# A change to a kernel

A Trainium2 kernel in Tile for eight cores. Each change is traced through the code before it is run; then its result is given, and at the end why.

## The inputs

From the reference program:

~~~python
kernel_name = 'mk_adaln_d1_jaxref_r8_272dc4'
~~~

The reference program's inputs, by name, type and shape, before any split over the cores:

~~~text
L0_attn_x: bfloat16 [8, 256, 256]
L0_attn_rms1_w: bfloat16 [256]
L0_attn_rms2_w: bfloat16 [256]
L0_attn_Wq: bfloat16 [256, 1536]
L0_attn_Wk: bfloat16 [256, 1536]
L0_attn_Wv: bfloat16 [256, 3072]
L0_attn_Wa: bfloat16 [256, 32]
L0_attn_Wb: bfloat16 [256, 32]
L0_attn_Wg: bfloat16 [256, 3072]
L0_attn_dt_bias: bfloat16 [32]
L0_attn_A_log: bfloat16 [32]
L0_attn_conv_q_w: bfloat16 [1536, 4]
L0_attn_conv_k_w: bfloat16 [1536, 4]
L0_attn_conv_v_w: bfloat16 [3072, 4]
L0_attn_gnorm_w: bfloat16 [96]
L0_attn_Wo: bfloat16 [3072, 256]
L0_attn_W1: bfloat16 [256, 704]
L0_attn_W3: bfloat16 [256, 704]
L0_attn_W2: bfloat16 [704, 256]
L0_ffn_gate_w: bfloat16 [256, 8]
L0_ffn_w1: bfloat16 [8, 256, 128]
L0_ffn_b1: bfloat16 [8, 128]
L0_ffn_w2: bfloat16 [8, 128, 256]
L0_ffn_b2: bfloat16 [8, 256]
L0_ffn_shared_w1: bfloat16 [256, 256]
L0_ffn_shared_b1: bfloat16 [256]
L0_ffn_shared_w2: bfloat16 [256, 256]
L0_ffn_shared_b2: bfloat16 [256]
L0_c: bfloat16 [8, 256]
L0_wmod: bfloat16 [256, 1536]
~~~

## The kernel

This version passes the check below. Parts that the changes do not touch are left out, as marked.

~~~python
from contextlib import ExitStack
from concourse import bass, mybir
F32 = mybir.dt.float32
BF = mybir.dt.bfloat16
I32 = mybir.dt.int32
AF = mybir.ActivationFunctionType
ALU = mybir.AluOpType
AX = mybir.AxisListType
CORES = ("core_a", "core_b", "hbm")
T, D = 256, 256
H, DK, DV = 32, 48, 96
NG, GH = 8, 4
INTER = 704
RMS_EPS = 1e-5
L2_EPS = 1e-6
LN_EPS = 1e-5
def input_shard_spec():
    return {
        "L0_attn_x": (CORES, None, None),
        "L0_c": (CORES, None),
    }
def kernel(tc, ins, outs):
    nc = tc.nc
    out = outs[0][:, :, :]
    ins = {k: v[tuple(slice(None) for _ in v.shape)] for k, v in ins.items()}
    es = ExitStack()
    with es:
        const = es.enter_context(tc.tile_pool(name="const", bufs=1))
        work = es.enter_context(tc.tile_pool(name="work", bufs=2))
        grp = es.enter_context(tc.tile_pool(name="grp", bufs=1))
        rot = es.enter_context(tc.tile_pool(name="rot", bufs=3))
        psum = es.enter_context(tc.tile_pool(name="psum", bufs=2, space=bass.MemoryType.PSUM))
        _body(tc, nc, ins, out, const, work, grp, rot, psum)
def _body(tc, nc, ins, out, const, work, grp, rot, psum):
    NOSYNC = mybir.DependencyInfo(mybir.DependencyClass.NoSync, mybir.DependencyReason.DATA)
    V, S, G, PE = nc.vector, nc.scalar, nc.gpsimd, nc.tensor
    class Bank:
        def __init__(self, shape, dtype=F32, tag="d", bufs=4):
            self.t = psum.tile(shape, dtype, name="ps_" + tag, tag=tag, bufs=bufs)
            self.last = None
        def mm(self, o, lhsT, rhs, start=True, stop=True):
            i = PE.matmul(o, lhsT=lhsT, rhs=rhs, start=start, stop=stop, skip_group_check=True)
            self._chain(i)
        def tr(self, o, in_, ident):
            self._chain(PE.transpose(o, in_, ident))
        def _chain(self, i):
            if self.last is not None:
                tc.add_manual_dep(i.ins, self.last, NOSYNC, reason="bank order")
            self.last = i.ins.name
    def rsqrt(x, n, tag):
        y = work.tile([128, n], F32, name=tag + "y", tag=f"rsy{n}")
        t = work.tile([128, n], F32, name=tag + "t", tag=f"rst{n}")
        V.tensor_scalar(y[:].bitcast(I32), x.bitcast(I32), -0.5, 1597463007.0, ALU.mult, ALU.add)
        for it in range(3):
            V.tensor_tensor(t[:], x, y[:], ALU.mult)
            V.scalar_tensor_tensor(t[:], t[:], -0.5, y[:], ALU.mult, ALU.mult)
            V.scalar_tensor_tensor(x if it == 2 else y[:], t[:], 1.5, y[:], ALU.add, ALU.mult)
    def bc(ap, shape):
        return ap.to_broadcast(shape)
    xt = const.tile([128, 2, 256], BF, name="xt")
    nc.sync.dma_start(out=xt[:], in_=ins["L0_attn_x"][0].rearrange("(a p) d -> p a d", p=128))
    ct = const.tile([128, 2], BF, name="ct")
    nc.sync.dma_start(out=ct[:], in_=ins["L0_c"][0].rearrange("(k p) -> p k", p=128))
    wmod = grp.tile([128, 2, 1536], BF, name="wmod", tag="wmod", bufs=1)
    wmod_d = ins["L0_wmod"].rearrange("(k p) n -> p k n", p=128)
    nc.sync.dma_start(out=wmod[:, :, 0:512], in_=wmod_d[:, :, 0:512])
    nc.sync.dma_start(out=wmod[:, :, 512:1536], in_=wmod_d[:, :, 512:1536])
    wab = const.tile([128, 2, 64], BF, name="wab")
    nc.sync.dma_start(out=wab[:, :, 0:32], in_=ins["L0_attn_Wa"].rearrange("(k p) n -> p k n", p=128))
    nc.sync.dma_start(out=wab[:, :, 32:64], in_=ins["L0_attn_Wb"].rearrange("(k p) n -> p k n", p=128))
    rms1 = const.tile([128, 2], BF, name="rms1")
    nc.sync.dma_start(out=rms1[:], in_=ins["L0_attn_rms1_w"].rearrange("(k p) -> p k", p=128))
    cwqk_in = const.tile([16, 2, 2, 192], BF, name="cwqk_in")
    nc.sync.dma_start(out=cwqk_in[:, 0], in_=ins["L0_attn_conv_k_w"].rearrange("(h r c) k -> h r (c k)", r=2, c=DK))
    nc.sync.dma_start(out=cwqk_in[:, 1], in_=ins["L0_attn_conv_q_w"].rearrange("(h r c) k -> h r (c k)", r=2, c=DK))
    cwv_in = const.tile([24, 512], BF, name="cwv_in")
    nc.sync.dma_start(out=cwv_in[:], in_=ins["L0_attn_conv_v_w"].rearrange("(i p) k -> i (p k)", p=128))
    dtb = const.tile([128, 32], BF, name="dtb")
    nc.sync.dma_start(out=dtb[:], in_=bc(ins["L0_attn_dt_bias"].unsqueeze(0), [128, 32]))
    alog = const.tile([128, 32], BF, name="alog")
    nc.sync.dma_start(out=alog[:], in_=bc(ins["L0_attn_A_log"].unsqueeze(0), [128, 32]))
# ... lines 82 to 85 left out
    def group_weights(g):
        wqk = grp.tile([128, 2, 2, 4, 2, 64], BF, name="wqk", bufs=2)
        st = grp.tile([128, 2, 2, 384], BF, name="wst", bufs=1)
        nc.sync.dma_start(out=st[:, 0], in_=wk_d[:, :, g * 384:(g + 1) * 384])
        nc.sync.dma_start(out=st[:, 1], in_=wq_d[:, :, g * 384:(g + 1) * 384])
        V.memset(wqk[:, :, :, :, :, 48:64], 0.0)
        for w in range(2):
            for k in range(2):
                V.tensor_copy(out=wqk[:, k, w, :, :, 0:48], in_=st[:, w, k].rearrange("p (h r c) -> p h r c", r=2, c=DK))
        wv = grp.tile([128, 2, 768], BF, name="wv", bufs=2)
        wg = grp.tile([128, 2, 768], BF, name="wg", bufs=2)
        nc.sync.dma_start(out=wv[:], in_=wv_d[:, :, g * 768:(g + 1) * 768])
        nc.sync.dma_start(out=wg[:], in_=wg_d[:, :, g * 768:(g + 1) * 768])
        return wqk, wv, wg
    gw = {0: group_weights(0), 1: group_weights(1)}
    wo = const.tile([128, 24, 256], BF, name="wo")
    wo_d = ins["L0_attn_Wo"].rearrange("(i p) n -> p i n", p=128)
    for i in range(2):
        nc.sync.dma_start(out=wo[:, i * 12:(i + 1) * 12], in_=wo_d[:, i * 12:(i + 1) * 12])
    gnw = const.tile([128, 3], BF, name="gnw")
    gn_d = ins["L0_attn_gnorm_w"].unsqueeze(1)
    for i, p0, p1, c0 in ((0, 0, 96, 0), (0, 96, 128, 0), (1, 0, 64, 32), (1, 64, 128, 0), (2, 0, 32, 64), (2, 32, 128, 0)):
        nc.sync.dma_start(out=gnw[p0:p1, i:i + 1], in_=gn_d[c0:c0 + p1 - p0])
    rms2 = const.tile([128, 2], BF, name="rms2")
    nc.sync.dma_start(out=rms2[:], in_=ins["L0_attn_rms2_w"].rearrange("(k p) -> p k", p=128))
    ones = const.tile([128, 128], BF, name="ones")
    V.memset(ones[:], 1.0)
    ident = const.tile([128, 128], BF, name="ident")
    G.affine_select(out=ident[:], in_=ones[:], pattern=[[1, 128]], compare_op=ALU.is_equal, fill=0.0, base=0, channel_multiplier=-1)
    triu = const.tile([128, 128], BF, name="triu")
    G.affine_select(out=triu[:], in_=ones[:], pattern=[[1, 128]], compare_op=ALU.is_ge, fill=0.0, base=0, channel_multiplier=-1)
    sfx = const.tile([128, 128], BF, name="sfx")
    G.affine_select(out=sfx[:], in_=ones[:], pattern=[[-1, 128]], compare_op=ALU.is_ge, fill=0.0, base=-1, channel_multiplier=1)
    blk1 = const.tile([128, 2], BF, name="blk1")
    V.memset(blk1[:], 0.0)
    V.memset(blk1[0:64, 0:1], 1.0)
    V.memset(blk1[64:128, 1:2], 1.0)
    neg = const.tile([128, 4, 128], BF, name="neg")
    V.memset(neg[:], 0.0)
    G.affine_select(out=neg[:], in_=neg[:], pattern=[[0, 4], [1, 128]], compare_op=ALU.is_ge, fill=-30000.0, base=0, channel_multiplier=-1)
    hsel = const.tile([4, 2, 128], BF, name="hsel")
    V.memset(hsel[:], 1.0)
    G.affine_select(out=hsel[:].rearrange("p a (r c) -> p (a r) c", r=2), in_=hsel[:].rearrange("p a (r c) -> p (a r) c", r=2),
                    pattern=[[1, 4], [0, 64]], compare_op=ALU.is_equal, fill=0.0, base=0, channel_multiplier=-1)
    wmask = const.tile([128, 7, 64], BF, name="wmask")
    V.memset(wmask[:], -1.0)
    for n in range(7):
        wm = wmask[:, n].rearrange("p (a b) -> p a b", b=1 << n)
        G.affine_select(out=wm, in_=wm, pattern=[[-(2 << n), 64 >> n], [0, 1 << n]], compare_op=ALU.is_ge, fill=0.0, base=-(1 << n), channel_multiplier=1)
        G.affine_select(out=wm, in_=wm, pattern=[[2 << n, 64 >> n], [0, 1 << n]], compare_op=ALU.is_ge, fill=0.0, base=(2 << n) - 1, channel_multiplier=-1)
    Wbuf = [[const.tile([128, 8, 128], BF, name=f"Wn{i}_{n}") for n in range(7)] for i in range(2)]
    for i in range(2):
        for n in range(7):
            G.memset(Wbuf[i][n][:].bitcast(F32), 0.0)
    dsel = const.tile([96, 32], BF, name="dsel")
    for i in range(3):
        G.affine_select(out=dsel[32 * i:32 * i + 32], in_=ones[32 * i:32 * i + 32, 0:32], pattern=[[1, 32]], compare_op=ALU.is_equal, fill=0.0, base=0, channel_multiplier=-1)
    dL = [const.tile([128, 128], BF, name=f"dL{c}") for c in range(2)]
    dR = [const.tile([128, 32, 128], BF, name=f"dR{c}", tag=f"dR{c}") for c in range(2)]
    for c in range(2):
        S.copy(out=dR[c][0:96], in_=bc(dsel[:].unsqueeze(2), [96, 32, 128]))
        V.memset(dL[c][96:128], 1.0)
    cps = Bank([128, 2, 4, 16], BF)
    cwqk = const.tile([128, 16, 2, 4], BF, name="cwqk")
    V.memset(cwqk[:], 0.0)
    for w in range(2):
        for r in range(2):
            v = cwqk_in[:, w, r].rearrange("h (c k) -> h c k", k=4)
            for k in range(4):
                cps.tr(cps.t[r * 64:r * 64 + 48, w, k], v[:, :, k], ident[0:16, 0:16])
    for r in range(2):
        V.tensor_copy(out=cwqk[r * 64:r * 64 + 48], in_=cps.t[r * 64:r * 64 + 48].rearrange("p w k h -> p h w k"))
    cps = Bank([128, 4, 24], BF)
    cwv = const.tile([128, 24, 4], BF, name="cwv")
    v = cwv_in[:].rearrange("i (c k) -> i c k", k=4)
    for k in range(4):
        cps.tr(cps.t[:, k], v[:, :, k], ident[0:24, 0:24])
    V.tensor_copy(out=cwv[:], in_=cps.t[:].rearrange("p k i -> p i k"))
    cth = work.tile([128, 2], F32, name="cth")
    S.activation(cth[:], ct[:], AF.Tanh, scale=0.5)
    V.tensor_scalar(cth[:], cth[:], 0.5, 0.5, ALU.mult, ALU.add)
    cs = work.tile([128, 2], F32, name="cs")
    V.tensor_tensor(cs[:], cth[:], ct[:], ALU.mult)
    csb = const.tile([128, 2, 128], BF, name="csb")
    V.tensor_copy(out=csb[:], in_=bc(cs[:].unsqueeze(2), [128, 2, 128]))
    mod = const.tile([128, 6, 256], F32, name="mod")
    def mod_part(i):
        b = Bank([128, 512])
        for k in range(2):
            b.mm(b.t[:], csb[:, k], wmod[:, k, i * 512:(i + 1) * 512], start=k == 0, stop=k == 1)
        V.tensor_copy(out=mod[:, 2 * i:2 * i + 2], in_=b.t[:].rearrange("p (a d) -> p a d", a=2))
    def one_plus(i):
        V.tensor_scalar(mod[:, i], mod[:, i], 1.0, None, ALU.add)
    def clamp(i):
        both = work.tile([128, 2, 256], F32, name="clamp", tag="h2", bufs=1)
        a, s = both[:, 0], both[:, 1]
        V.scalar_tensor_tensor(a, mod[:, i], -1.0, mod[:, i], ALU.mult, ALU.max)
        V.tensor_scalar(a, a, 0.25, None, ALU.max)
        V.tensor_scalar(s, mod[:, i], 0.0, 2.0, ALU.is_ge, ALU.mult)
        V.tensor_scalar(s, s, -1.0, None, ALU.add)
        V.tensor_tensor(mod[:, i], a, s, ALU.mult)
    mod_part(0)
    one_plus(1)
    def ln_stats(src, tagp):
        st = work.tile([128, 6], F32, name=tagp + "st")
        V.bn_stats(out=st[:], in_=src)
        mv = work.tile([128, 2], F32, name=tagp + "mv")
        V.bn_aggr(out=mv[:], in_=st[:])
        return mv
    def layernorm_mod(dst, src, scale_i, shift_i, tagp):
        mv = ln_stats(src, tagp)
        rs = work.tile([128, 1], F32, name=tagp + "rs")
        V.tensor_scalar(rs[:], mv[:, 1:2], LN_EPS, None, ALU.add)
        rsqrt(rs[:], 1, tagp)
        V.tensor_scalar(dst, src, mv[:, 0:1], rs[:], ALU.subtract, ALU.mult)
        V.tensor_tensor(dst, dst, mod[:, scale_i], ALU.mult)
        V.tensor_tensor(dst, dst, mod[:, shift_i], ALU.add)
    def rms_scale(src, tagp):
        mv = ln_stats(src, tagp)
        ms = work.tile([128, 1], F32, name=tagp + "ms")
        V.tensor_tensor(ms[:], mv[:, 0:1], mv[:, 0:1], ALU.mult)
        V.tensor_tensor(ms[:], ms[:], mv[:, 1:2], ALU.add)
        V.tensor_scalar(ms[:], ms[:], RMS_EPS, None, ALU.add)
        rsqrt(ms[:], 1, tagp)
        return ms
    def transposed(dst, src, wcol):
        for k in range(2):
            b = Bank([128, 256], BF)
            for c in range(2):
                b.tr(b.t[:, c * 128:(c + 1) * 128], src[:, c, k * 128:(k + 1) * 128], ident[:])
            if wcol is None:
                V.tensor_copy(out=dst[:, k], in_=b.t[:])
            else:
                V.tensor_scalar(dst[:, k], b.t[:], wcol[:, k:k + 1], None, ALU.mult)
    h = const.tile([128, 2, 256], F32, name="h", tag="h")
    hr = work.tile([128, 2, 256], BF, name="hr", tag="ff", bufs=1)
    for c in range(2):
        layernorm_mod(h[:, c], xt[:, c], 1, 0, "ln1")
        ms = rms_scale(h[:, c], "r1")
        V.tensor_scalar(hr[:, c], h[:, c], ms[:], None, ALU.mult)
    hT = const.tile([128, 2, 256], BF, name="hT")
    rms1f = const.tile([128, 2], F32, name="rms1f")
    V.tensor_copy(out=rms1f[:], in_=rms1[:])
    rms2f = const.tile([128, 2], F32, name="rms2f")
    V.tensor_copy(out=rms2f[:], in_=rms2[:])
    transposed(hT, hr, rms1f)
    bab = Bank([128, 2, 64])
    for c in range(2):
        for k in range(2):
            bab.mm(bab.t[:, c], hT[:, k, c * 128:(c + 1) * 128], wab[:, k], start=k == 0, stop=k == 1)
    sp = work.tile([128, 2, 32], F32, name="sp")
    V.tensor_tensor(sp[:], bab.t[:, :, 0:32], bc(dtb[:].unsqueeze(1), [128, 2, 32]), ALU.add)
    beta = const.tile([128, 2, 32], F32, name="beta")
    S.activation(beta[:], bab.t[:, :, 32:64], AF.Tanh, scale=0.5)
    V.tensor_scalar(beta[:], beta[:], 0.5, 0.5, ALU.mult, ALU.add)
    S.activation(sp[:], sp[:], AF.Softplus)
    ea = work.tile([128, 32], F32, name="ea")
    S.activation(ea[:], alog[:], AF.Exp)
    gg = work.tile([128, 2, 32], F32, name="gg")
    V.tensor_tensor(gg[:], sp[:], bc(ea[:].unsqueeze(1), [128, 2, 32]), ALU.mult)
    V.tensor_scalar(gg[:], gg[:], -1.0, -88.0, ALU.mult, ALU.max)
    gp = const.tile([128, 2, 3, 32], BF, name="gp")
    gres = work.tile([128, 2, 32], F32, name="gres")
    V.tensor_copy(out=gp[:, :, 0], in_=gg[:])
    V.tensor_tensor(gres[:], gg[:], gp[:, :, 0], ALU.subtract)
    V.tensor_copy(out=gp[:, :, 1], in_=gres[:])
    V.tensor_tensor(gres[:], gres[:], gp[:, :, 1], ALU.subtract)
    V.tensor_copy(out=gp[:, :, 2], in_=gres[:])
    E = const.tile([128, 32, 2, 128], BF, name="E", tag="E")
# ... lines 255 to 259 left out
    ecum = const.tile([128, 2, 32], F32, name="ecum")
    S.activation(ecum[:], bcum.t[:], AF.Exp)
    for c in range(2):
        bG = Bank([96, 128])
        g3 = work.tile([128, 3, 3, 32], BF, name="g3")
        V.tensor_copy(out=g3[:], in_=bc(gp[:, c].unsqueeze(2), [128, 3, 3, 32]))
        for i in range(3):
            bG.mm(bG.t[:], g3[:, i].rearrange("p a h -> p (a h)"), triu[:], start=i == 0, stop=i == 2)
        par = work.tile([96, 128], BF, name="gpart", bufs=1)
        r1 = work.tile([96, 128], F32, name="gr1", bufs=1)
        V.tensor_copy(out=par[:], in_=bG.t[:])
        V.tensor_tensor(r1[:], bG.t[:], par[:], ALU.subtract)
        mid = work.tile([96, 128], BF, name="gmid", bufs=1)
        V.tensor_copy(out=mid[:], in_=r1[:])
        V.tensor_copy(out=par[32:64], in_=mid[32:64])
        V.tensor_tensor(r1[64:96], r1[64:96], mid[64:96], ALU.subtract)
        V.tensor_copy(out=par[64:96], in_=r1[64:96])
# ... lines 277 to 279 left out
    for g in range(NG):
        for c in range(2):
            for h0 in (g * GH,):
                b = Bank([128, 4, 128])
                b.mm(b.t[:], dL[c][0:99], dR[c][0:99, h0:h0 + 4], start=True, stop=False)
                b.mm(b.t[:], ident[:], neg[:], start=False, stop=True)
                S.activation(E[:, h0:h0 + 4, c], b.t[:], AF.Exp)
    w13 = const.tile([128, 2, 2, INTER], BF, name="w13", tag="dR0")
    nc.sync.dma_start(out=w13[:, 0], in_=ins["L0_attn_W1"].rearrange("(k p) n -> p k n", p=128))
    nc.sync.dma_start(out=w13[:, 1], in_=ins["L0_attn_W3"].rearrange("(k p) n -> p k n", p=128))
    gwt = const.tile([128, 2, 8], BF, name="gwt")
    nc.sync.dma_start(out=gwt[:], in_=ins["L0_ffn_gate_w"].rearrange("(k p) n -> p k n", p=128))
    late1 = const.tile([128, 4096], BF, name="late1", tag="dR1")
# ... lines 293 to 299 left out
    b1in = const.tile([10, 128], BF, name="b1in")
    nc.sync.dma_start(out=b1in[0:8], in_=ins["L0_ffn_b1"][:, :])
    nc.sync.dma_start(out=b1in[8:10], in_=ins["L0_ffn_shared_b1"].rearrange("(e n) -> e n", n=128))
    b2 = const.tile([8, 256], BF, name="b2")
    nc.sync.dma_start(out=b2[:], in_=ins["L0_ffn_b2"][:, :])
    sb2 = const.tile([1, 256], BF, name="sb2")
    nc.sync.dma_start(out=sb2[:], in_=ins["L0_ffn_shared_b2"].unsqueeze(0))
    gnf = const.tile([128, 3], F32, name="gnf")
    V.tensor_copy(out=gnf[:], in_=gnw[:])
    wov = wo[:].rearrange("p (a i) n -> p a i n", i=3)
    for i in range(3):
        V.tensor_scalar(wov[:, :, i], wov[:, :, i], gnf[:, i:i + 1], None, ALU.mult)
    NPB = 4
    pbuf = [const.tile([128, 2, 259], BF, name=f"pbuf{i}") for i in range(NPB)]
    for p in pbuf:
        V.memset(p[:, :, 0:3], 0.0)
    pcnt = [0]
    def next_p():
        pcnt[0] += 1
        return pbuf[pcnt[0] % NPB]
    oacc = const.tile([128, 2, 256], F32, name="oacc")
    st = [dict() for _ in range(NG)]
    def conv(g):
        me = st[g]
        if g % 2 == 0:
            me["w"] = gw.pop(g // 2)
            if g // 2 + 2 < NG // 2:
                gw[g // 2 + 2] = group_weights(g // 2 + 2)
        else:
            me["w"] = st[g - 1]["w"]
        wqk, wv, wg = me["w"]
        kq = me["kq"] = grp.tile([128, 2, 8, 128], BF, name="kq", tag="kq", bufs=3)
        bss = Bank([128, 2, 4, 2], tag="s", bufs=1)
        for hl in range(2):
            hp = g * 2 + hl
            wl = (g % 2) * 2 + hl
            dg = rot.tile([128, 8, 128], BF, name="dgqk", tag="dgqk", bufs=2)
# ... lines 337 to 349 left out
            sq = rot.tile([128, 4, 128], BF, name="sq", bufs=2)
# ... lines 351 to 354 left out
        vt = me["vt"] = grp.tile([128, 2, 384], BF, name="vt", bufs=3)
        gt = me["gt"] = grp.tile([128, 2, 384], BF, name="gt", bufs=3)
        o0 = (g % 2) * 384
        ps, dvs = [], []
        for j in range(3):
            dv = rot.tile([128, 4, 128], BF, name="dgv", tag="dgv", bufs=4)
# ... lines 361 to 372 left out
        hs = slice(g * GH, (g + 1) * GH)
        rk = grp.tile([128, 2, 2, 2], F32, name="rk", bufs=2)
        V.tensor_scalar(rk[:], bss.t[:, :, 0:2].rearrange("p h c r -> p c h r"), L2_EPS, None, ALU.add)
        epsq = me["epsq"] = grp.tile([128, 2, 4], F32, name="epsq", bufs=3)
        V.tensor_scalar(epsq[:].rearrange("p c (h r) -> p c h r", r=2), bss.t[:, :, 2:4].rearrange("p h c r -> p c h r"),
                        L2_EPS, float(DK) * RMS_EPS, ALU.add, ALU.mult)
        rsqrt(rk[:].rearrange("p c h r -> p (c h r)"), 8, "rk")
        rkf = rk[:].rearrange("p c h r -> p c (h r)")
        brk = grp.tile([128, 2, 4], F32, name="brk", bufs=2)
        V.tensor_tensor(brk[:], beta[:, :, hs], rkf, ALU.mult)
        st2 = grp.tile([128, 4, 4], BF, name="st2", bufs=2)
        V.tensor_tensor(st2[:, 0:2], brk[:], rkf, ALU.mult)
        V.tensor_tensor(st2[:, 2], st2[:, 1], ecum[:, 1, hs], ALU.mult)
        V.tensor_copy(out=st2[:, 3], in_=ecum[:, 1, hs])
# ... lines 387 to 398 left out
        st2T = grp.tile([4, 4, 128], BF, name="st2T", bufs=2)
        V.tensor_copy(out=st2T[:], in_=bst.t[:])
# ... lines 401 to 411 left out
        yield
    def delta(g):
        me = st[g]
        kq, vt, gt, epsq = me["kq"], me["vt"], me["gt"], me["epsq"]
        hs = slice(g * GH, (g + 1) * GH)
        X = grp.tile([128, 8, 128], BF, name="X", bufs=2)
        Y = grp.tile([128, 8, 128], BF, name="Y", bufs=2)
        idv = ident[:].rearrange("p (a w) -> p a w", w=2)
        id0, id1 = (bc(idv[:, :, w].unsqueeze(1), [128, 8, 64]) for w in range(2))
        G.tensor_copy(out=X[:, :, 1::2], in_=id1)
        G.tensor_copy(out=Y[:, :, 0::2], in_=id0)
        BP = grp.tile([128, GH, 2, 2, 128], BF, name="BP", tag="BP", bufs=2)
# ... lines 424 to 431 left out
        for n in range(7):
            bsz = 1 << n
            nb = 64 // bsz
            Wn = Wbuf[g % 2][n]
            def half(t, which, q=slice(None)):
                return t.rearrange("p q (a w b) -> p q a w b", w=2, b=bsz)[:, q, :, which]
            def flat(t, q=slice(None)):
                return t[:, q].rearrange("p q (a b) -> p q a b", b=bsz)
            b = Bank([128, 8, 64])
# ... lines 441 to 450 left out
            if n == 0:
                V.tensor_tensor(X[:, :, 0::2], Wn[:, :, 0::2], id0, ALU.add)
            elif n < 6:
                bx = Bank([128, 8, 64])
                bx.mm(flat(bx.t[:]), ident[:], half(X[:], 0), start=True, stop=False)
                for q in range(8):
                    bx.mm(bx.t[:, q].rearrange("p (a b) -> p a b", b=bsz), Y[:, q], half(Wn[:], 0, q), start=False, stop=True)
            by = Bank([128, 8, 64])
            by.mm(flat(by.t[:]), ident[:], id1.unsqueeze(3) if n == 0 else half(Y[:], 1), start=True, stop=False)
            for q in range(8):
                rhs = idv[:, :, 1].unsqueeze(2) if n == 0 else half(Y[:], 1, q)
                by.mm(by.t[:, q].rearrange("p (a b) -> p a b", b=bsz), Wn[:, q], rhs, start=False, stop=True)
            if bx is not None:
                S.copy(out=half(X[:], 0), in_=flat(bx.t[:]))
            if n % 2 == 0:
                V.tensor_copy(out=half(Y[:], 1), in_=flat(by.t[:]))
            else:
                S.copy(out=half(Y[:], 1), in_=flat(by.t[:]))
            yield
        dl = grp.tile([128, 2, 4, DV], BF, name="dl", bufs=2)
# ... lines 471 to 473 left out
        S.copy(out=dl[:, 0], in_=b.t[:])
# ... lines 475 to 477 left out
        kt = grp.tile([128, 4, 64], BF, name="kt", bufs=2)
        V.tensor_tensor(kt[:], bk.t[:].rearrange("p h (r c) -> p (h r) c", c=64), bc(ecum[:, 0, hs].unsqueeze(2), [128, 4, 64]), ALU.mult)
        S1 = grp.tile([128, 2, 2, DV], BF, name="S1", bufs=2)
# ... lines 481 to 485 left out
        V.tensor_copy(out=S1[0:64, :, 0], in_=b.t[0:64, :, 0:DV])
        S.copy(out=S1[64:128, :, 1], in_=b.t[64:128, :, DV:2 * DV])
        yield
        rhs1 = grp.tile([128, 384], BF, name="rhs1", bufs=2)
# ... lines 490 to 497 left out
        S.copy(out=dl[:, 1], in_=b.t[:])
        yield
        og = grp.tile([128, 2, 384], BF, name="og", bufs=2)
        oss = work.tile([128, 2, 4], F32, name="oss")
        for c in range(2):
# ... lines 503 to 507 left out
            osq = work.tile([128, 4, DV], BF, name="osq")
# ... lines 509 to 511 left out
        yield
        V.scalar_tensor_tensor(oss[:], oss[:], 1.0 / DV, epsq[:], ALU.mult, ALU.add)
        rsqrt(oss[:].rearrange("p c h -> p (c h)"), 8, "o")
        for c in range(2):
            ogv = og[:, c].rearrange("p (h v) -> p h v", v=DV)
            G.tensor_tensor(ogv, ogv, bc(oss[:, c].unsqueeze(2), [128, 4, DV]), ALU.mult)
        yield
        b = Bank([128, 3, 2, 128], BF)
# ... lines 520 to 522 left out
        ogT = me["ogT"] = grp.tile([128, 3, 2, 128], BF, name="ogT", bufs=3)
        S.copy(out=ogT[:], in_=b.t[:])
# ... lines 525 to 531 left out
        yield
    def late_mod():
        mod_part(1)
        yield
        mod_part(2)
        yield
        one_plus(4)
        clamp(2)
        clamp(5)
        yield
    for _ in conv(0):
# ... lines 543 to 562 left out
    we2 = grp.tile([128, 10, 256], BF, name="we2", tag="wmod", bufs=1)
    nc.sync.dma_start(out=we2[:, 0:8], in_=ins["L0_ffn_w2"].rearrange("e p n -> p e n"))
    nc.sync.dma_start(out=we2[:, 8:10], in_=ins["L0_ffn_shared_w2"].rearrange("(e p) n -> p e n", p=128))
    ff = work.tile([128, 2, 256], BF, name="ff", tag="ff", bufs=1)
    for c in range(2):
        ms = rms_scale(oacc[:, c], "r2")
        V.tensor_scalar(ff[:, c], oacc[:, c], ms[:], None, ALU.mult)
    ffT = const.tile([128, 2, 256], BF, name="ffT")
    transposed(ffT, ff, rms2f)
    tail = const.tile([128, 8192], BF, name="tail", tag="E")
    hid = tail[:, 6656:8192].rearrange("p (i t) -> p i t", i=6)
    he = tail[:, 4096:6656].rearrange("p (e t) -> p e t", e=10)
    every = tail[:, 0:4096].rearrange("p (r f) -> p r f", r=8)
    for i in range(6):
# ... lines 577 to 581 left out
        sl = work.tile([128, 256], BF, name="sl")
# ... lines 583 to 589 left out
    x1 = const.tile([128, 2, 256], F32, name="x1", tag="h")
# ... lines 591 to 593 left out
    h2 = work.tile([128, 2, 256], F32, name="h2", tag="h2", bufs=1)
    h2b = work.tile([128, 2, 256], BF, name="h2b", bufs=1)
    for c in range(2):
        layernorm_mod(h2[:, c], x1[:, c], 4, 3, "ln2")
    V.tensor_copy(out=h2b[:], in_=h2[:])
    h2T = const.tile([128, 2, 256], BF, name="h2T")
    transposed(h2T, h2b, None)
# ... lines 601 to 604 left out
    lg = work.tile([128, 2, 8], F32, name="lg")
    V.tensor_copy(out=lg[:], in_=bl.t[:])
    gates = work.tile([128, 2, 8], BF, name="gates")
    for c in range(2):
        top = work.tile([128, 8], F32, name="top")
        V.max(out=top[:], in_=lg[:, c])
        th = work.tile([128, 1], F32, name="th")
        V.tensor_tensor(th[:], top[:, 0:1], top[:, 1:2], ALU.subtract)
        S.activation(th[:], th[:], AF.Tanh, scale=0.5)
        p2 = work.tile([128, 1], F32, name="p2")
        V.tensor_scalar(p2[:], th[:], -0.5, 0.5, ALU.mult, ALU.add)
        ga = work.tile([128, 8], F32, name="ga")
# ... lines 617 to 622 left out
    gT = work.tile([8, 2, 128], BF, name="gT")
    V.tensor_copy(out=gT[:], in_=bt.t[:])
    bb1 = Bank([128, 10], BF)
    bb1.tr(bb1.t[:], b1in[:], ident[0:10, 0:10])
    b1t = const.tile([128, 10], F32, name="b1t")
    V.tensor_copy(out=b1t[:], in_=bb1.t[:])
# ... lines 629 to 647 left out
    res = work.tile([128, 2, 256], F32, name="res", tag="h2", bufs=1)
    V.tensor_tensor(res[:], b.t[:], bc(mod[:, 5].unsqueeze(1), [128, 2, 256]), ALU.mult)
    mine = const.tile([128, 512], BF, name="mine")
# ... lines 651 to 657 left out
~~~

## The check

Each version is built for the chip and then run in the instruction-level simulator with its race detector on. The run must end, and the outputs must be finite and agree with the reference within bounds. A version can fail by a data race, a semaphore race, a deadlock, NaN or inf, wrong values, a read of memory that it has not written, or a refusal by the build. The simulator fills memory that was never written with NaN and refuses most reads of bytes that still belong to an earlier tile. Tile gives a tile its slot at its first write; tiles of one tag take their slots in the order in which the code first writes them, while other ready work may be reordered; a deadlock over slots is found when the kernel is built.

## Change 1, to the kernel above

~~~diff
--- before.py
+++ after.py
@@ -47,38 +47,45 @@
             if self.last is not None:
                 tc.add_manual_dep(i.ins, self.last, NOSYNC, reason="bank order")
             self.last = i.ins.name
-    def rsqrt(x, n, tag):
-        y = work.tile([128, n], F32, name=tag + "y", tag=f"rsy{n}")
-        t = work.tile([128, n], F32, name=tag + "t", tag=f"rst{n}")
-        V.tensor_scalar(y[:].bitcast(I32), x.bitcast(I32), -0.5, 1597463007.0, ALU.mult, ALU.add)
+    def rsqrt(x, n, tag, e=None):
+        e = e or V
+        y = work.tile([128, n], F32, name=tag + "y", tag=f"rsy{n}{tag}")
+        t = work.tile([128, n], F32, name=tag + "t", tag=f"rst{n}{tag}")
+        e.tensor_scalar(y[:].bitcast(I32), x.bitcast(I32), -0.5, 1597463007.0, ALU.mult, ALU.add)
         for it in range(3):
-            V.tensor_tensor(t[:], x, y[:], ALU.mult)
-            V.scalar_tensor_tensor(t[:], t[:], -0.5, y[:], ALU.mult, ALU.mult)
-            V.scalar_tensor_tensor(x if it == 2 else y[:], t[:], 1.5, y[:], ALU.add, ALU.mult)
+            if e is V:
+                e.tensor_tensor(t[:], x, y[:], ALU.mult)
+                e.scalar_tensor_tensor(t[:], t[:], -0.5, y[:], ALU.mult, ALU.mult)
+                e.scalar_tensor_tensor(x if it == 2 else y[:], t[:], 1.5, y[:], ALU.add, ALU.mult)
+            else:
+                e.tensor_tensor(t[:], x, y[:], ALU.mult)
+                e.tensor_tensor(t[:], t[:], y[:], ALU.mult)
+                e.tensor_scalar(t[:], t[:], -0.5, 1.5, ALU.mult, ALU.add)
+                e.tensor_tensor(x if it == 2 else y[:], t[:], y[:], ALU.mult)
     def bc(ap, shape):
         return ap.to_broadcast(shape)
     xt = const.tile([128, 2, 256], BF, name="xt")
-    nc.sync.dma_start(out=xt[:], in_=ins["L0_attn_x"][0].rearrange("(a p) d -> p a d", p=128))
-    ct = const.tile([128, 2], BF, name="ct")
-    nc.sync.dma_start(out=ct[:], in_=ins["L0_c"][0].rearrange("(k p) -> p k", p=128))
+    xt_d = ins["L0_attn_x"][0].rearrange("(a p) d -> p a d", p=128)
     wmod = grp.tile([128, 2, 1536], BF, name="wmod", tag="wmod", bufs=1)
     wmod_d = ins["L0_wmod"].rearrange("(k p) n -> p k n", p=128)
+    ct = const.tile([128, 2], BF, name="ct")
+    nc.scalar.dma_start(out=ct[:], in_=ins["L0_c"][0].rearrange("(k p) -> p k", p=128))
+    nc.sync.dma_start(out=xt[:], in_=xt_d)
     nc.sync.dma_start(out=wmod[:, :, 0:512], in_=wmod_d[:, :, 0:512])
-    nc.sync.dma_start(out=wmod[:, :, 512:1536], in_=wmod_d[:, :, 512:1536])
+    cwqk_in = const.tile([16, 2, 2, 192], BF, name="cwqk_in")
+    nc.scalar.dma_start(out=cwqk_in[:, 0], in_=ins["L0_attn_conv_k_w"].rearrange("(h r c) k -> h r (c k)", r=2, c=DK))
+    nc.scalar.dma_start(out=cwqk_in[:, 1], in_=ins["L0_attn_conv_q_w"].rearrange("(h r c) k -> h r (c k)", r=2, c=DK))
+    cwv_in = const.tile([24, 512], BF, name="cwv_in")
+    nc.scalar.dma_start(out=cwv_in[:], in_=ins["L0_attn_conv_v_w"].rearrange("(i p) k -> i (p k)", p=128))
     wab = const.tile([128, 2, 64], BF, name="wab")
-    nc.sync.dma_start(out=wab[:, :, 0:32], in_=ins["L0_attn_Wa"].rearrange("(k p) n -> p k n", p=128))
-    nc.sync.dma_start(out=wab[:, :, 32:64], in_=ins["L0_attn_Wb"].rearrange("(k p) n -> p k n", p=128))
+    nc.scalar.dma_start(out=wab[:, :, 0:32], in_=ins["L0_attn_Wa"].rearrange("(k p) n -> p k n", p=128))
+    nc.scalar.dma_start(out=wab[:, :, 32:64], in_=ins["L0_attn_Wb"].rearrange("(k p) n -> p k n", p=128))
     rms1 = const.tile([128, 2], BF, name="rms1")
     nc.sync.dma_start(out=rms1[:], in_=ins["L0_attn_rms1_w"].rearrange("(k p) -> p k", p=128))
-    cwqk_in = const.tile([16, 2, 2, 192], BF, name="cwqk_in")
-    nc.sync.dma_start(out=cwqk_in[:, 0], in_=ins["L0_attn_conv_k_w"].rearrange("(h r c) k -> h r (c k)", r=2, c=DK))
-    nc.sync.dma_start(out=cwqk_in[:, 1], in_=ins["L0_attn_conv_q_w"].rearrange("(h r c) k -> h r (c k)", r=2, c=DK))
-    cwv_in = const.tile([24, 512], BF, name="cwv_in")
-    nc.sync.dma_start(out=cwv_in[:], in_=ins["L0_attn_conv_v_w"].rearrange("(i p) k -> i (p k)", p=128))
+    alog = const.tile([128, 32], BF, name="alog")
+    nc.sync.dma_start(out=alog[:], in_=bc(ins["L0_attn_A_log"].unsqueeze(0), [128, 32]))
     dtb = const.tile([128, 32], BF, name="dtb")
     nc.sync.dma_start(out=dtb[:], in_=bc(ins["L0_attn_dt_bias"].unsqueeze(0), [128, 32]))
-    alog = const.tile([128, 32], BF, name="alog")
-    nc.sync.dma_start(out=alog[:], in_=bc(ins["L0_attn_A_log"].unsqueeze(0), [128, 32]))
     wk_d = ins["L0_attn_Wk"].rearrange("(k p) n -> p k n", p=128)
     wq_d = ins["L0_attn_Wq"].rearrange("(k p) n -> p k n", p=128)
     wv_d = ins["L0_attn_Wv"].rearrange("(k p) n -> p k n", p=128)
@@ -97,70 +104,15 @@
         nc.sync.dma_start(out=wv[:], in_=wv_d[:, :, g * 768:(g + 1) * 768])
         nc.sync.dma_start(out=wg[:], in_=wg_d[:, :, g * 768:(g + 1) * 768])
         return wqk, wv, wg
-    gw = {0: group_weights(0), 1: group_weights(1)}
-    wo = const.tile([128, 24, 256], BF, name="wo")
-    wo_d = ins["L0_attn_Wo"].rearrange("(i p) n -> p i n", p=128)
-    for i in range(2):
-        nc.sync.dma_start(out=wo[:, i * 12:(i + 1) * 12], in_=wo_d[:, i * 12:(i + 1) * 12])
-    gnw = const.tile([128, 3], BF, name="gnw")
-    gn_d = ins["L0_attn_gnorm_w"].unsqueeze(1)
-    for i, p0, p1, c0 in ((0, 0, 96, 0), (0, 96, 128, 0), (1, 0, 64, 32), (1, 64, 128, 0), (2, 0, 32, 64), (2, 32, 128, 0)):
-        nc.sync.dma_start(out=gnw[p0:p1, i:i + 1], in_=gn_d[c0:c0 + p1 - p0])
-    rms2 = const.tile([128, 2], BF, name="rms2")
-    nc.sync.dma_start(out=rms2[:], in_=ins["L0_attn_rms2_w"].rearrange("(k p) -> p k", p=128))
     ones = const.tile([128, 128], BF, name="ones")
     V.memset(ones[:], 1.0)
     ident = const.tile([128, 128], BF, name="ident")
     G.affine_select(out=ident[:], in_=ones[:], pattern=[[1, 128]], compare_op=ALU.is_equal, fill=0.0, base=0, channel_multiplier=-1)
-    triu = const.tile([128, 128], BF, name="triu")
-    G.affine_select(out=triu[:], in_=ones[:], pattern=[[1, 128]], compare_op=ALU.is_ge, fill=0.0, base=0, channel_multiplier=-1)
-    sfx = const.tile([128, 128], BF, name="sfx")
-    G.affine_select(out=sfx[:], in_=ones[:], pattern=[[-1, 128]], compare_op=ALU.is_ge, fill=0.0, base=-1, channel_multiplier=1)
-    blk1 = const.tile([128, 2], BF, name="blk1")
-    V.memset(blk1[:], 0.0)
-    V.memset(blk1[0:64, 0:1], 1.0)
-    V.memset(blk1[64:128, 1:2], 1.0)
-    neg = const.tile([128, 4, 128], BF, name="neg")
-    V.memset(neg[:], 0.0)
-    G.affine_select(out=neg[:], in_=neg[:], pattern=[[0, 4], [1, 128]], compare_op=ALU.is_ge, fill=-30000.0, base=0, channel_multiplier=-1)
-    hsel = const.tile([4, 2, 128], BF, name="hsel")
-    V.memset(hsel[:], 1.0)
-    G.affine_select(out=hsel[:].rearrange("p a (r c) -> p (a r) c", r=2), in_=hsel[:].rearrange("p a (r c) -> p (a r) c", r=2),
-                    pattern=[[1, 4], [0, 64]], compare_op=ALU.is_equal, fill=0.0, base=0, channel_multiplier=-1)
-    wmask = const.tile([128, 7, 64], BF, name="wmask")
-    V.memset(wmask[:], -1.0)
-    for n in range(7):
-        wm = wmask[:, n].rearrange("p (a b) -> p a b", b=1 << n)
-        G.affine_select(out=wm, in_=wm, pattern=[[-(2 << n), 64 >> n], [0, 1 << n]], compare_op=ALU.is_ge, fill=0.0, base=-(1 << n), channel_multiplier=1)
-        G.affine_select(out=wm, in_=wm, pattern=[[2 << n, 64 >> n], [0, 1 << n]], compare_op=ALU.is_ge, fill=0.0, base=(2 << n) - 1, channel_multiplier=-1)
-    Wbuf = [[const.tile([128, 8, 128], BF, name=f"Wn{i}_{n}") for n in range(7)] for i in range(2)]
-    for i in range(2):
-        for n in range(7):
-            G.memset(Wbuf[i][n][:].bitcast(F32), 0.0)
     dsel = const.tile([96, 32], BF, name="dsel")
     for i in range(3):
         G.affine_select(out=dsel[32 * i:32 * i + 32], in_=ones[32 * i:32 * i + 32, 0:32], pattern=[[1, 32]], compare_op=ALU.is_equal, fill=0.0, base=0, channel_multiplier=-1)
     dL = [const.tile([128, 128], BF, name=f"dL{c}") for c in range(2)]
     dR = [const.tile([128, 32, 128], BF, name=f"dR{c}", tag=f"dR{c}") for c in range(2)]
-    for c in range(2):
-        S.copy(out=dR[c][0:96], in_=bc(dsel[:].unsqueeze(2), [96, 32, 128]))
-        V.memset(dL[c][96:128], 1.0)
-    cps = Bank([128, 2, 4, 16], BF)
-    cwqk = const.tile([128, 16, 2, 4], BF, name="cwqk")
-    V.memset(cwqk[:], 0.0)
-    for w in range(2):
-        for r in range(2):
-            v = cwqk_in[:, w, r].rearrange("h (c k) -> h c k", k=4)
-            for k in range(4):
-                cps.tr(cps.t[r * 64:r * 64 + 48, w, k], v[:, :, k], ident[0:16, 0:16])
-    for r in range(2):
-        V.tensor_copy(out=cwqk[r * 64:r * 64 + 48], in_=cps.t[r * 64:r * 64 + 48].rearrange("p w k h -> p h w k"))
-    cps = Bank([128, 4, 24], BF)
-    cwv = const.tile([128, 24, 4], BF, name="cwv")
-    v = cwv_in[:].rearrange("i (c k) -> i c k", k=4)
-    for k in range(4):
-        cps.tr(cps.t[:, k], v[:, :, k], ident[0:24, 0:24])
-    V.tensor_copy(out=cwv[:], in_=cps.t[:].rearrange("p k i -> p i k"))
     cth = work.tile([128, 2], F32, name="cth")
     S.activation(cth[:], ct[:], AF.Tanh, scale=0.5)
     V.tensor_scalar(cth[:], cth[:], 0.5, 0.5, ALU.mult, ALU.add)
@@ -169,6 +121,8 @@
     csb = const.tile([128, 2, 128], BF, name="csb")
     V.tensor_copy(out=csb[:], in_=bc(cs[:].unsqueeze(2), [128, 2, 128]))
     mod = const.tile([128, 6, 256], F32, name="mod")
+    ea = work.tile([128, 32], F32, name="ea")
+    S.activation(ea[:], alog[:], AF.Exp)
     def mod_part(i):
         b = Bank([128, 512])
         for k in range(2):
@@ -186,28 +140,8 @@
         V.tensor_tensor(mod[:, i], a, s, ALU.mult)
     mod_part(0)
     one_plus(1)
-    def ln_stats(src, tagp):
-        st = work.tile([128, 6], F32, name=tagp + "st")
-        V.bn_stats(out=st[:], in_=src)
-        mv = work.tile([128, 2], F32, name=tagp + "mv")
-        V.bn_aggr(out=mv[:], in_=st[:])
-        return mv
-    def layernorm_mod(dst, src, scale_i, shift_i, tagp):
-        mv = ln_stats(src, tagp)
-        rs = work.tile([128, 1], F32, name=tagp + "rs")
-        V.tensor_scalar(rs[:], mv[:, 1:2], LN_EPS, None, ALU.add)
-        rsqrt(rs[:], 1, tagp)
-        V.tensor_scalar(dst, src, mv[:, 0:1], rs[:], ALU.subtract, ALU.mult)
-        V.tensor_tensor(dst, dst, mod[:, scale_i], ALU.mult)
-        V.tensor_tensor(dst, dst, mod[:, shift_i], ALU.add)
-    def rms_scale(src, tagp):
-        mv = ln_stats(src, tagp)
-        ms = work.tile([128, 1], F32, name=tagp + "ms")
-        V.tensor_tensor(ms[:], mv[:, 0:1], mv[:, 0:1], ALU.mult)
-        V.tensor_tensor(ms[:], ms[:], mv[:, 1:2], ALU.add)
-        V.tensor_scalar(ms[:], ms[:], RMS_EPS, None, ALU.add)
-        rsqrt(ms[:], 1, tagp)
-        return ms
+    for c in range(2):
+        S.copy(out=dR[c][0:96], in_=bc(dsel[:].unsqueeze(2), [96, 32, 128]))
     def transposed(dst, src, wcol):
         for k in range(2):
             b = Bank([128, 256], BF)
@@ -219,28 +153,95 @@
                 V.tensor_scalar(dst[:, k], b.t[:], wcol[:, k:k + 1], None, ALU.mult)
     h = const.tile([128, 2, 256], F32, name="h", tag="h")
     hr = work.tile([128, 2, 256], BF, name="hr", tag="ff", bufs=1)
-    for c in range(2):
-        layernorm_mod(h[:, c], xt[:, c], 1, 0, "ln1")
-        ms = rms_scale(h[:, c], "r1")
-        V.tensor_scalar(hr[:, c], h[:, c], ms[:], None, ALU.mult)
+    def stats2(src, tagp):
+        st = work.tile([128, 2, 6], F32, name=tagp + "st", tag="lnst")
+        mv = work.tile([128, 2, 2], F32, name=tagp + "mv", tag="lnmv")
+        for c in range(2):
+            V.bn_stats(out=st[:, c], in_=src[:, c])
+            V.bn_aggr(out=mv[:, c], in_=st[:, c])
+        return mv
+    def layernorm_mod(dst, src, scale_i, shift_i, tagp):
+        mv = stats2(src, tagp)
+        rs = work.tile([128, 2], F32, name=tagp + "rs", tag="lnrs")
+        V.tensor_scalar(rs[:], mv[:, :, 1], LN_EPS, None, ALU.add)
+        rsqrt(rs[:], 2, "")
+        for c in range(2):
+            V.tensor_scalar(dst[:, c], src[:, c], mv[:, c, 0:1], rs[:, c:c + 1], ALU.subtract, ALU.mult)
+            V.tensor_tensor(dst[:, c], dst[:, c], mod[:, scale_i], ALU.mult)
+            V.tensor_tensor(dst[:, c], dst[:, c], mod[:, shift_i], ALU.add)
+    def rms_scaled(dst, src, tagp):
+        mv = stats2(src, tagp)
+        ms = work.tile([128, 2], F32, name=tagp + "ms", tag="lnrs")
+        V.tensor_tensor(ms[:], mv[:, :, 0], mv[:, :, 0], ALU.mult)
+        V.scalar_tensor_tensor(ms[:], ms[:], RMS_EPS, mv[:, :, 1], ALU.add, ALU.add)
+        rsqrt(ms[:], 2, "")
+        for c in range(2):
+            V.tensor_scalar(dst[:, c], src[:, c], ms[:, c:c + 1], None, ALU.mult)
+    layernorm_mod(h, xt, 1, 0, "ln1")
+    rms_scaled(hr, h, "r1")
     hT = const.tile([128, 2, 256], BF, name="hT")
     rms1f = const.tile([128, 2], F32, name="rms1f")
     V.tensor_copy(out=rms1f[:], in_=rms1[:])
-    rms2f = const.tile([128, 2], F32, name="rms2f")
-    V.tensor_copy(out=rms2f[:], in_=rms2[:])
     transposed(hT, hr, rms1f)
+    triu = const.tile([128, 128], BF, name="triu")
+    G.affine_select(out=triu[:], in_=ones[:], pattern=[[1, 128]], compare_op=ALU.is_ge, fill=0.0, base=0, channel_multiplier=-1)
+    sfx = const.tile([128, 128], BF, name="sfx")
+    G.affine_select(out=sfx[:], in_=ones[:], pattern=[[-1, 128]], compare_op=ALU.is_ge, fill=0.0, base=-1, channel_multiplier=1)
+    blk1 = const.tile([128, 2], BF, name="blk1")
+    V.memset(blk1[:], 0.0)
+    V.memset(blk1[0:64, 0:1], 1.0)
+    V.memset(blk1[64:128, 1:2], 1.0)
+    neg = const.tile([128, 4, 128], BF, name="neg")
+    V.memset(neg[:], 0.0)
+    G.affine_select(out=neg[:], in_=neg[:], pattern=[[0, 4], [1, 128]], compare_op=ALU.is_ge, fill=-30000.0, base=0, channel_multiplier=-1)
+    for c in range(2):
+        V.memset(dL[c][96:128], 1.0)
+    gw = {0: group_weights(0)}
+    cps = Bank([128, 2, 4, 16], BF)
+    cwqk = const.tile([128, 16, 2, 4], BF, name="cwqk")
+    V.memset(cwqk[:], 0.0)
+    for w in range(2):
+        for r in range(2):
+            v = cwqk_in[:, w, r].rearrange("h (c k) -> h c k", k=4)
+            for k in range(4):
+                cps.tr(cps.t[r * 64:r * 64 + 48, w, k], v[:, :, k], ident[0:16, 0:16])
+    for r in range(2):
+        V.tensor_copy(out=cwqk[r * 64:r * 64 + 48], in_=cps.t[r * 64:r * 64 + 48].rearrange("p w k h -> p h w k"))
+    cps = Bank([128, 4, 24], BF)
+    cwv = const.tile([128, 24, 4], BF, name="cwv")
+    v = cwv_in[:].rearrange("i (c k) -> i c k", k=4)
+    for k in range(4):
+        cps.tr(cps.t[:, k], v[:, :, k], ident[0:24, 0:24])
+    V.tensor_copy(out=cwv[:], in_=cps.t[:].rearrange("p k i -> p i k"))
+    hsel = const.tile([4, 2, 128], BF, name="hsel")
+    V.memset(hsel[:], 1.0)
+    G.affine_select(out=hsel[:].rearrange("p a (r c) -> p (a r) c", r=2), in_=hsel[:].rearrange("p a (r c) -> p (a r) c", r=2),
+                    pattern=[[1, 4], [0, 64]], compare_op=ALU.is_equal, fill=0.0, base=0, channel_multiplier=-1)
+    wmask = const.tile([128, 5, 64], BF, name="wmask")
+    V.memset(wmask[:], -1.0)
+    for n in range(5):
+        wm = wmask[:, n].rearrange("p (a b) -> p a b", b=1 << n)
+        G.affine_select(out=wm, in_=wm, pattern=[[-(2 << n), 64 >> n], [0, 1 << n]], compare_op=ALU.is_ge, fill=0.0, base=-(1 << n), channel_multiplier=1)
+        G.affine_select(out=wm, in_=wm, pattern=[[2 << n, 64 >> n], [0, 1 << n]], compare_op=ALU.is_ge, fill=0.0, base=(2 << n) - 1, channel_multiplier=-1)
+    Wbuf = [[const.tile([128, 8, 128], BF, name=f"Wn{i}_{n}") for n in range(7)] for i in range(2)]
+    for n in range(7):
+        (G if n % 2 else V).memset(Wbuf[0][n][:].bitcast(F32), 0.0)
+    for n in range(7):
+        G.memset(Wbuf[1][n][:].bitcast(F32), 0.0)
+    NPB = 4
+    pbuf = [const.tile([128, 2, 259], BF, name=f"pbuf{i}") for i in range(NPB)]
+    for p in pbuf:
+        V.memset(p[:, :, 0:3], 0.0)
     bab = Bank([128, 2, 64])
     for c in range(2):
         for k in range(2):
             bab.mm(bab.t[:, c], hT[:, k, c * 128:(c + 1) * 128], wab[:, k], start=k == 0, stop=k == 1)
     sp = work.tile([128, 2, 32], F32, name="sp")
     V.tensor_tensor(sp[:], bab.t[:, :, 0:32], bc(dtb[:].unsqueeze(1), [128, 2, 32]), ALU.add)
+    S.activation(sp[:], sp[:], AF.Softplus)
     beta = const.tile([128, 2, 32], F32, name="beta")
     S.activation(beta[:], bab.t[:, :, 32:64], AF.Tanh, scale=0.5)
     V.tensor_scalar(beta[:], beta[:], 0.5, 0.5, ALU.mult, ALU.add)
-    S.activation(sp[:], sp[:], AF.Softplus)
-    ea = work.tile([128, 32], F32, name="ea")
-    S.activation(ea[:], alog[:], AF.Exp)
     gg = work.tile([128, 2, 32], F32, name="gg")
     V.tensor_tensor(gg[:], sp[:], bc(ea[:].unsqueeze(1), [128, 2, 32]), ALU.mult)
     V.tensor_scalar(gg[:], gg[:], -1.0, -88.0, ALU.mult, ALU.max)
@@ -284,6 +285,19 @@
                 b.mm(b.t[:], dL[c][0:99], dR[c][0:99, h0:h0 + 4], start=True, stop=False)
                 b.mm(b.t[:], ident[:], neg[:], start=False, stop=True)
                 S.activation(E[:, h0:h0 + 4, c], b.t[:], AF.Exp)
+    gw[1] = group_weights(1)
+    wo = const.tile([128, 24, 256], BF, name="wo")
+    wo_d = ins["L0_attn_Wo"].rearrange("(i p) n -> p i n", p=128)
+    for i in range(2):
+        nc.sync.dma_start(out=wo[:, i * 12:(i + 1) * 12], in_=wo_d[:, i * 12:(i + 1) * 12])
+    gnw = const.tile([128, 3], BF, name="gnw")
+    gn_d = ins["L0_attn_gnorm_w"].unsqueeze(1)
+    for i, p0, p1, c0 in ((0, 0, 96, 0), (0, 96, 128, 0), (1, 0, 64, 32), (1, 64, 128, 0), (2, 0, 32, 64), (2, 32, 128, 0)):
+        nc.sync.dma_start(out=gnw[p0:p1, i:i + 1], in_=gn_d[c0:c0 + p1 - p0])
+    rms2 = const.tile([128, 2], BF, name="rms2")
+    nc.sync.dma_start(out=rms2[:], in_=ins["L0_attn_rms2_w"].rearrange("(k p) -> p k", p=128))
+    rms2f = const.tile([128, 2], F32, name="rms2f")
+    V.tensor_copy(out=rms2f[:], in_=rms2[:])
     w13 = const.tile([128, 2, 2, INTER], BF, name="w13", tag="dR0")
     nc.sync.dma_start(out=w13[:, 0], in_=ins["L0_attn_W1"].rearrange("(k p) n -> p k n", p=128))
     nc.sync.dma_start(out=w13[:, 1], in_=ins["L0_attn_W3"].rearrange("(k p) n -> p k n", p=128))
@@ -309,10 +323,6 @@
     wov = wo[:].rearrange("p (a i) n -> p a i n", i=3)
     for i in range(3):
         V.tensor_scalar(wov[:, :, i], wov[:, :, i], gnf[:, i:i + 1], None, ALU.mult)
-    NPB = 4
-    pbuf = [const.tile([128, 2, 259], BF, name=f"pbuf{i}") for i in range(NPB)]
-    for p in pbuf:
-        V.memset(p[:, :, 0:3], 0.0)
     pcnt = [0]
     def next_p():
         pcnt[0] += 1
@@ -323,8 +333,6 @@
         me = st[g]
         if g % 2 == 0:
             me["w"] = gw.pop(g // 2)
-            if g // 2 + 2 < NG // 2:
-                gw[g // 2 + 2] = group_weights(g // 2 + 2)
         else:
             me["w"] = st[g - 1]["w"]
         wqk, wv, wg = me["w"]
@@ -376,14 +384,14 @@
         epsq = me["epsq"] = grp.tile([128, 2, 4], F32, name="epsq", bufs=3)
         V.tensor_scalar(epsq[:].rearrange("p c (h r) -> p c h r", r=2), bss.t[:, :, 2:4].rearrange("p h c r -> p c h r"),
                         L2_EPS, float(DK) * RMS_EPS, ALU.add, ALU.mult)
-        rsqrt(rk[:].rearrange("p c h r -> p (c h r)"), 8, "rk")
+        rsqrt(rk[:].rearrange("p c h r -> p (c h r)"), 8, "rk", G)
         rkf = rk[:].rearrange("p c h r -> p c (h r)")
         brk = grp.tile([128, 2, 4], F32, name="brk", bufs=2)
-        V.tensor_tensor(brk[:], beta[:, :, hs], rkf, ALU.mult)
+        G.tensor_tensor(brk[:], beta[:, :, hs], rkf, ALU.mult)
         st2 = grp.tile([128, 4, 4], BF, name="st2", bufs=2)
-        V.tensor_tensor(st2[:, 0:2], brk[:], rkf, ALU.mult)
-        V.tensor_tensor(st2[:, 2], st2[:, 1], ecum[:, 1, hs], ALU.mult)
-        V.tensor_copy(out=st2[:, 3], in_=ecum[:, 1, hs])
+        G.tensor_tensor(st2[:, 0:2], brk[:], rkf, ALU.mult)
+        G.tensor_tensor(st2[:, 2], st2[:, 1], ecum[:, 1, hs], ALU.mult)
+        G.tensor_copy(out=st2[:, 3], in_=ecum[:, 1, hs])
         for c in range(2):
             cb = Bank([128, 384], tag="pc", bufs=3)
             for j in range(3):
@@ -409,6 +417,8 @@
             for k in range(2):
                 b.mm(b.t[:], hT[:, k, c * 128:(c + 1) * 128], wg[:, k, o0:o0 + 384], start=k == 0, stop=k == 1)
             S.activation(gt[:, c], b.t[:], AF.Silu)
+        if g % 2 == 1 and g // 2 + 2 < NG // 2:
+            gw[g // 2 + 2] = group_weights(g // 2 + 2)
         yield
     def delta(g):
         me = st[g]
@@ -452,20 +462,31 @@
                 V.tensor_tensor(X[:, :, 0::2], Wn[:, :, 0::2], id0, ALU.add)
             elif n < 6:
                 bx = Bank([128, 8, 64])
-                bx.mm(flat(bx.t[:]), ident[:], half(X[:], 0), start=True, stop=False)
+                if n < 5:
+                    bx.mm(flat(bx.t[:]), ident[:], half(X[:], 0), start=True, stop=False)
                 for q in range(8):
-                    bx.mm(bx.t[:, q].rearrange("p (a b) -> p a b", b=bsz), Y[:, q], half(Wn[:], 0, q), start=False, stop=True)
+                    bx.mm(bx.t[:, q].rearrange("p (a b) -> p a b", b=bsz), Y[:, q], half(Wn[:], 0, q), start=n == 5, stop=True)
             by = Bank([128, 8, 64])
-            by.mm(flat(by.t[:]), ident[:], id1.unsqueeze(3) if n == 0 else half(Y[:], 1), start=True, stop=False)
+            if n in (1, 3):
+                by.mm(flat(by.t[:]), ident[:], half(Y[:], 1), start=True, stop=False)
             for q in range(8):
                 rhs = idv[:, :, 1].unsqueeze(2) if n == 0 else half(Y[:], 1, q)
-                by.mm(by.t[:, q].rearrange("p (a b) -> p a b", b=bsz), Wn[:, q], rhs, start=False, stop=True)
-            if bx is not None:
-                S.copy(out=half(X[:], 0), in_=flat(bx.t[:]))
-            if n % 2 == 0:
-                V.tensor_copy(out=half(Y[:], 1), in_=flat(by.t[:]))
+                by.mm(by.t[:, q].rearrange("p (a b) -> p a b", b=bsz), Wn[:, q], rhs, start=n not in (1, 3), stop=True)
+            if n < 5:
+                if bx is not None:
+                    S.copy(out=half(X[:], 0), in_=flat(bx.t[:]))
+                if n == 0:
+                    V.tensor_tensor(Y[:, :, 1::2], by.t[:], id1, ALU.add)
+                elif n % 2 == 0:
+                    V.tensor_tensor(half(Y[:], 1), flat(by.t[:]), half(Y[:], 1), ALU.add)
+                else:
+                    S.copy(out=half(Y[:], 1), in_=flat(by.t[:]))
             else:
-                S.copy(out=half(Y[:], 1), in_=flat(by.t[:]))
+                for a in range(nb):
+                    r1, r2 = slice(2 * a * bsz, (2 * a + 1) * bsz), slice((2 * a + 1) * bsz, (2 * a + 2) * bsz)
+                    if bx is not None:
+                        S.copy(out=half(X[:], 0)[r2, :, a], in_=flat(bx.t[:])[r2, :, a])
+                    V.tensor_copy(out=half(Y[:], 1)[r1, :, a], in_=flat(by.t[:])[r1, :, a])
             yield
         dl = grp.tile([128, 2, 4, DV], BF, name="dl", bufs=2)
         b = Bank([128, 4, DV])
@@ -511,7 +532,7 @@
             V.tensor_tensor(og[:, c], b.t[:].rearrange("p q v -> p (q v)"), gt[:, c], ALU.mult)
         yield
         V.scalar_tensor_tensor(oss[:], oss[:], 1.0 / DV, epsq[:], ALU.mult, ALU.add)
-        rsqrt(oss[:].rearrange("p c h -> p (c h)"), 8, "o")
+        rsqrt(oss[:].rearrange("p c h -> p (c h)"), 8, "o", G)
         for c in range(2):
             ogv = og[:, c].rearrange("p (h v) -> p h v", v=DV)
             G.tensor_tensor(ogv, ogv, bc(oss[:, c].unsqueeze(2), [128, 4, DV]), ALU.mult)
@@ -564,9 +585,7 @@
     nc.sync.dma_start(out=we2[:, 0:8], in_=ins["L0_ffn_w2"].rearrange("e p n -> p e n"))
     nc.sync.dma_start(out=we2[:, 8:10], in_=ins["L0_ffn_shared_w2"].rearrange("(e p) n -> p e n", p=128))
     ff = work.tile([128, 2, 256], BF, name="ff", tag="ff", bufs=1)
-    for c in range(2):
-        ms = rms_scale(oacc[:, c], "r2")
-        V.tensor_scalar(ff[:, c], oacc[:, c], ms[:], None, ALU.mult)
+    rms_scaled(ff, oacc, "r2")
     ffT = const.tile([128, 2, 256], BF, name="ffT")
     transposed(ffT, ff, rms2f)
     tail = const.tile([128, 8192], BF, name="tail", tag="E")
@@ -593,8 +612,7 @@
     V.tensor_tensor(x1[:], x1[:], xt[:], ALU.add)
     h2 = work.tile([128, 2, 256], F32, name="h2", tag="h2", bufs=1)
     h2b = work.tile([128, 2, 256], BF, name="h2b", bufs=1)
-    for c in range(2):
-        layernorm_mod(h2[:, c], x1[:, c], 4, 3, "ln2")
+    layernorm_mod(h2, x1, 4, 3, "ln2")
     V.tensor_copy(out=h2b[:], in_=h2[:])
     h2T = const.tile([128, 2, 256], BF, name="h2T")
     transposed(h2T, h2b, None)
~~~

### Trace

1. The hunks in order.
- `rsqrt` gains an engine argument `e`, tags `rsy{n}{tag}`/`rst{n}{tag}`, and a second instruction form for engines other than V.
- The input loads are reordered: `ct`, `cwqk_in`, `cwv_in` and `wab` go to the scalar queue; `alog` and `dtb` swap; one `wmod` load line disappears.
- `gw`, `wo`, `gnw`, `rms2`, masks, `Wbuf`, the `cwqk`/`cwv` transposes and the dR/dL fills leave the top.
- `ea` moves up, and the dR copies move after `mod_part(0)`.
- `ln_stats`/`rms_scale` become `stats2`/`rms_scaled` over both chunks, with tags `lnst`, `lnmv`, `lnrs`.
- The constants return after `transposed(hT, ...)`; `wmask` shrinks from 7 to 5; `Wbuf[0]` memsets are split between V and G; `pbuf` moves up.
- `group_weights(1)`, `wo`, `gnw`, `rms2` and `rms2f` come after the E loop.
- conv: the prefetch moves to the end of odd g; the rk chain goes to G.
- delta: identity matmuls are dropped for some n, and evacuation changes for n = 5 and 6; the `oss` rsqrt goes to G.
- The tail uses the two-chunk helpers.

2. `rsqrt` on G. The calls pass `rk` and `oss`, which are SBUF tiles; `y` and `t` are SBUF too. The PSUM reads of `bss.t` that make `rk` and `epsq` remain `V.tensor_scalar`. The Trainium skill's PSUM page bars GpSimd from PSUM; no moved operand is there, since `beta`, `brk`, `st2` and `ecum` are SBUF. Arithmetic: t = x·y, t = x·y², t = 1.5 − 0.5·x·y², then y·t. The V form gives the same value. The third trip writes `x`. The chain stays on tile accesses that Tile orders by semaphores. No fault here.

3. Two-chunk statistics. `mv` is [128, 2, 2]; `mv[:, :, 1]` is [128, 2], matching `rs`. For c = 0 and 1, `bn_stats` writes `st[:, c]` (6 values) and `bn_aggr` writes `mv[:, c]`. RMS: `(mean² + RMS_EPS) + var` equals the former mean² + var + eps. `rsqrt(rs[:], 2, "")` uses [128, 2]. The callers pass tiles `h`, `xt`, `hr`, `x1`, `h2`, `oacc`, `ff`, all [128, 2, 256]. Tags `lnrs` and `lnmv` have 2 slots; the ln1 and r1 uses are sequential, and every tile is written before it is read. The sums agree.

4. The input loads, by bytes. Who writes each column of `wmod` (1536 columns per k)? Before, two lines did: `wmod[:, :, 0:512]` and `wmod[:, :, 512:1536]`. After, the first remains as context: `nc.sync.dma_start(out=wmod[:, :, 0:512], in_=wmod_d[:, :, 0:512])`. The second carries a minus sign. Is it added again further down? The plus lines after it load `cwqk_in`, `cwv_in`, `wab`, `alog`, then `wo`, `gnw` and `rms2` after the E loop; none names `wmod`. The next line naming tag `wmod` is `we2`, a different tile that takes the slot later.

5. Who reads columns 512:1536? `mod_part(i)` uses `rhs = wmod[:, k, i * 512:(i + 1) * 512]`. For i = 0 it reads 0:512, which is loaded. `late_mod` runs `mod_part(1)`, reading 512:1024, and `mod_part(2)`, reading 1024:1536, for k = 0 and 1. `wmod` is the only tile on tag `wmod` before `we2`, in a `bufs=1` slot, so nothing earlier filled those bytes. The moving operand of the first matmul of `mod_part(1)` is therefore memory that nobody wrote, filled with NaN. If that read went through, `b.t` would be NaN in all 512 columns, and `mod[:, 2:4]` would take it through `V.tensor_copy`; `mod[:, 4:6]` would follow. `mod[:, 3]` and `mod[:, 4]` go into `h2`, so the NaN would reach the output as well.

6. Could the left-out lines supply the load? Lines outside hunks are unaltered, and in the passing code the removed line was the visible loader of those columns. The printed part of the kernel contains no other. The lines that drive `late_mod` (543 to 562) are not printed; its results `mod[:, 4]` and `mod[:, 5]` are consumed by `layernorm_mod(h2, x1, 4, 3, "ln2")` and `res`, which have no other visible producer, so it has to run.

7. Moved constants. `ident` and `dsel` stay ahead of the transposes and dR copies. `triu` and `sfx` come before the E section. `rms2f` is written after the E loop, and its reader is `transposed(ffT, ff, rms2f)`. `ea` reads `alog`, loaded above it. `hsel`, `cwqk`, `cwv` and `pbuf` are written before `conv(0)`. Nothing here reads ahead of its writer.

8. Weight prefetch. `gw` holds 0 and then 1. conv(1) ends with `gw[2] = group_weights(2)`, after conv(0) and conv(1) have issued their reads of weight set 0, so the two-slot tag frees slot 0. conv(3) does the same for set 3; at g = 5, 5//2 + 2 = 4 is not below 4, so nothing is loaded. conv(6) pops 3. No slot cycle appears.

9. delta. n = 0: `by` gets one `start=True` matmul per q, then `V.tensor_tensor(Y[:, :, 1::2], by.t[:], id1, ALU.add)` adds the identity back. n = 2 and 4: the add of `half(Y[:], 1)` replaces the identity matmul. n = 1 and 3 keep it with `start=False` per q. A start flag clears bits for the whole bank, as the skill's PSUM page states, but each q then owns disjoint columns with one matmul, so data stays. n = 5: nb = 2, `r1` = 0:32 and 64:96, `r2` = 32:64 and 96:128, each starting on a quadrant; n = 6: nb = 1, `r1` = 0:64, with `bx` skipped. Dropping the identity term is sound there if the copied rows were zero in X and Y, which block-triangular inverses give.

10. `wmask` with 5 entries: its reader is in the left-out lines 441 to 450, which the diff does not alter. Whether index 5 or 6 is used cannot be read, so it adds doubt only about which failure appears first.

11. Weighing. The missing load of `wmod[:, :, 512:1536]` is certain on every schedule, because it is a missing writer and no ordering could cure it. The first event is `mod_part(1)` reading bytes never written; NaN in `mod` would follow if that read went through, and might be how it is reported. The forecast is failure by a read of unwritten memory, with NaN as the nearest alternative name.

Verdict before the run: it reads memory that it has not written, or goes out of bounds (chance of passing: 3 in 100).

### Result

The version read memory that it had not written, or went out of bounds.

~~~text
concourse.bass_interp.WorkerFailure: Worker process crashed during simulation: 1 (exit code 1), 2 (exit code 1), 3 (exit code 1), 4 (exit code 1), 5 (exit code 1), 6 (exit code 1), 7 (exit code 1), 8 (exit code 1)
Worker 1 raised RuntimeError: Attempt to read data for sbuf tensor wmod_110 (id: 7) accessed memory that's uninitialized
(The other workers' errors are in this exception's `raised`, and on stderr.)
~~~

## Trying a fix

Steps 4 and 5 found this fault: the message's `wmod_110` is the tile `wmod`, whose columns 512:1536 lost their only visible loader. Workers 1 to 8 all fail because the same load is absent on every core. The load returns behind `group_weights(0)`, before `late_mod`.

~~~diff
--- before.py
+++ after.py
@@ -198,4 +198,5 @@
         V.memset(dL[c][96:128], 1.0)
     gw = {0: group_weights(0)}
+    nc.sync.dma_start(out=wmod[:, :, 512:1536], in_=wmod_d[:, :, 512:1536])
     cps = Bank([128, 2, 4, 16], BF)
     cwqk = const.tile([128, 16, 2, 4], BF, name="cwqk")
~~~

With 0:512 already loaded, the new line completes all 1536 columns before `mod_part(1)` and `mod_part(2)` read them, and Tile orders those reads behind it. It opens no new tile and takes no space. The remaining risk is a fault hidden behind the first: values in `delta` for n = 5 and 6, or an order involving the moved G work. The build already accepted `wmask` with 5 entries. Success is likely. Chance of passing: 90 in 100.

The patched version passed the check.

The run confirms that the restored load cures the fault and that nothing else in change 1 fails the check; it does not test the other hunks one by one, and the patched version was not run on a chip. The patch gives up no part of the change except the removal of this line. Directly after the load of `wmod[:, :, 0:512]`, where the line stood before the change, would do too.

## Why change 1 failed

The deciding rule is the check's refusal of a read of memory that the version has not written; it comes from the message and the stated check. Before the change, the second `wmod` load protected these reads, since Tile orders it before them. A chip would be harmed too (not run): by the code, no instruction puts these weights in SBUF, so `mod[:, 2:6]` would be computed from whatever bytes lie there.

The trace in hindsight. The forecast was right, and steps 4 and 5 decided it.

One statement of step 9 is false. Step 9 says, without excepting n = 1 and 3, that "each q then owns disjoint columns with one matmul". At n = 1 and 3 each q's columns take two: the identity matmul with `start=True` over the whole bank, then the q matmul with `start=False`. One matmul per column holds for `by` at n = 0, 2, 4, 5 and 6. The slip is harmless: at n = 1 and 3 only the identity matmul sets the start flag, and the chain in `Bank` keeps it first, so no later flag clears the bits.

Step 6 inferred that `late_mod` runs although its driving lines are left out; the message supports this. Step 10 left the use of `wmask` indices 5 and 6 open, and step 9 took zero rows at n = 5 and 6 from block-triangular form; the patched version's pass settles both for the check.

To carry over. When a change reorders loads, pair every removed DMA line with an added one by destination and column range, then check that the loaded ranges cover every range that a later reader, such as a deferred generator, reaches.
